# A change to a kernel

A Trainium2 kernel in raw Bass. Each change is traced through the code before it is run; then its result is given, and at the end why.

## The inputs

From the reference program:

~~~python
kernel_name = 'mk_prb_d1_jaxref_r4_d8c6cd'
~~~

The reference program's inputs, by name, type and shape:

~~~text
L0_attn_x: float32 [8, 1024, 256]
L0_attn_in_proj_w: float32 [1160, 256]
L0_attn_conv_w: float32 [640, 4]
L0_attn_conv_b: float32 [640]
L0_attn_dt_bias: float32 [8]
L0_attn_lambda_base: float32 [8, 32]
L0_attn_theta_base: float32 [8, 32]
L0_attn_theta_w1: float32 [256, 48]
L0_attn_theta_w2: float32 [48, 256]
L0_attn_viscosity_eta: float32 [8, 32]
L0_attn_D: float32 [8]
L0_attn_norm_w: float32 [512]
L0_attn_out_proj_w: float32 [256, 512]
L0_ffn_router_w: float32 [256, 8]
L0_ffn_router_b: float32 [8]
L0_ffn_expert_w: float32 [8, 256, 256]
L0_ffn_expert_b: float32 [8, 256]
~~~

## The kernel

This version passes the check below. Parts that the changes do not touch are left out, as marked.

~~~python
import concourse.bass as bass
from concourse import mybir
from contextlib import ExitStack
import math
F32 = mybir.dt.float32
I32 = mybir.dt.int32
ALU = mybir.AluOpType
ACT = mybir.ActivationFunctionType
AX_X = mybir.AxisListType.X
P = 128
BATCH, SEQ, D_MODEL = 8, 1024, 256
TOKENS = BATCH * SEQ
KT = D_MODEL // P
D_INNER, HEADS, HEADDIM, NBLK, LORA, D_CONV = 512, 8, 64, 32, 48, 4
PAIRS = HEADS // 2
# ... lines 16 to 19 left out
MT = 256
TPM = MT // P
CH = 64
CPT, CPM = P // CH, MT // CH
MPS = SEQ // MT
# ... lines 25 to 31 left out
LEVELS = int(math.log2(CH))
TRIG = TWO_PI * (1.0 - 2.0 ** -22)
CONST, _at = {}, 0
for _n, _w in (("ident", P), ("causal", P), ("before", P), ("ones", P), ("restart", MT), ("tilestart", TILES * EXPERTS),
               ("first", EXPERTS), ("slot", SLOT_TILES), ("quarter", 1), ("halfpi", 1), ("minushalf", 8), ("ownhead", 2)):
# ... lines 37 to 44 left out
def mixer_and_experts(nc, x, const, halvings, cols, w_in, w_small, w_lora1, w_lora2, w_out, rows, w_exp, b_exp, out):
    ctx = ExitStack()
    with ctx:
        def sb(name, shape, dt=F32):
            return ctx.enter_context(nc.sbuf_tensor(name, shape, dt))
# ... lines 50 to 99 left out
        ident = k("ident")
# ... lines 101 to 125 left out
        with nc.Block() as block:
            @block.sync
            def _(sp):
                for dst, src in ((cst[:, :], const), (col[:, :], cols), (win[:, :, :], w_in), (wsm[:, :, :], w_small),
# ... lines 130 to 132 left out
                    sp.dma_start(dst, src).then_inc(weights_in, 16)
# ... lines 134 to 140 left out
            def _(dve):
                with dve.Fori(0, HALF) as i:
                    for b in range(2):
# ... lines 144 to 154 left out
                        nc.vector.tensor_scalar(veps[:, :], mv[:, :, 1], LN_EPS, None, ALU.add).then_inc(a_veps, 1)
# ... lines 156 to 160 left out
                        for t in range(GROUP):
                            nc.vector.tensor_scalar(a_xn[b][:, t, :], a_in[b][:, t, :], rstd[b][:, t:t + 1], shift[b][:, t:t + 1],
                                                    ALU.mult, ALU.add).then_inc(a_norm[b], 1)
# ... lines 164 to 166 left out
                        nc.vector.tensor_tensor(dt_tok[:, bass.ds(g * GROUP, GROUP), :], small[:, :, 0:HEADS],
                                                rowc[:, None, 0:HEADS].broadcast_to([P, GROUP, HEADS]), ALU.add).then_inc(a_read[b], 1)
                        nc.vector.tensor_tensor(logits[:, bass.ds(g * GROUP, GROUP), :], small[:, :, HEADS:],
                                                rowc[:, None, HEADS:].broadcast_to([P, GROUP, HEADS]), ALU.add).then_inc(a_read[b], 1)
# ... lines 171 to 241 left out
        with nc.Block() as block:
# ... lines 243 to 254 left out
            def _(dve):
# ... lines 256 to 274 left out
                step(nc.vector.scalar_tensor_tensor(u, u, 0.0, f4, ALU.max, ALU.add))
                step(nc.vector.tensor_reduce(t64[1], onehot, AX_X, ALU.add))
# ... lines 277 to 287 left out
                step(nc.vector.tensor_tensor_scan(incl.rearrange("p e t -> p (e t)"), k("tilestart"), counts, 0.0, ALU.mult, ALU.add))
                step(nc.vector.tensor_scalar(e8[0], incl[:, :, TILES - 1], float(P - 1), None, ALU.add))
# ... lines 290 to 292 left out
                step(nc.vector.tensor_tensor_scan(e8[2], k("ones")[:, 0:EXPERTS], e8[1], 0.0, ALU.mult, ALU.add))
# ... lines 294 to 297 left out
                step(nc.vector.tensor_tensor(f2, f2, earlier, ALU.add))
                step(nc.vector.tensor_tensor(f2, f2, over(e8[3][:, None, :], TILES, EXPERTS), ALU.add))
                step(nc.vector.tensor_tensor(f2, f2, onehot, ALU.mult))
                step(nc.vector.tensor_reduce(t64[3], f2, AX_X, ALU.add))
# ... lines 302 to 304 left out
                step(nc.vector.tensor_reduce(ends, ge, AX_X, ALU.add))
# ... lines 306 to 310 left out
                step(nc.vector.scalar_tensor_tensor(lam_rows[:, 0], lam_rows[:, 1], (math.pi / 2) ** 2, lam_rows[:, 0], ALU.mult, ALU.add))
# ... lines 312 to 330 left out
            def _(pe):
                pe.wait_ge(rv, 18)
                flat = onehot.rearrange("p t e -> p (t e)")
                nc.tensor.matmul(bank(3), k("before"), flat, start=True, stop=True).then_inc(rp, 1)
                nc.tensor.matmul(bank(2), k("ones"), flat, start=True, stop=True).then_inc(rp, 1)
                dt_flat = dt_tok[:, :, :].rearrange("p t h -> p (t h)")
                for n in range(4):
                    last = nc.tensor.transpose(bank(4)[:, n * P:(n + 1) * P], dt_flat[:, n * P:(n + 1) * P], ident)
# ... lines 339 to 355 left out
        with nc.Block() as block:
# ... lines 357 to 363 left out
            def _(pe):
                with pe.Fori(0, E_HALF) as i:
                    for b in range(2):
                        pe.wait_ge(e_loaded[b], 16 * i + 16)
                        pe.wait_ge(e_evac[b], i)
                        for t in range(GROUP):
                            for kt in range(KT):
                                last = nc.tensor.transpose(e_T[b][:, kt, t * P:(t + 1) * P], e_in[b][:, t, kt * P:(kt + 1) * P], ident)
# ... lines 372 to 396 left out
            def _(dve):
                with dve.Fori(0, E_HALF) as i:
                    for b in range(2):
                        dve.wait_ge(e_mm[b], i + 1)
                        dve.wait_ge(e_stored[b], 16 * i)
                        for t in range(GROUP):
                            e = dve.value_load(tile_expert[0:1, bass.ds((2 * i + b) * GROUP + t, 1)], min_val=0, max_val=EXPERTS - 1)
                            nc.vector.tensor_tensor(e_out[b][:, t, :], e_Y[b][:, t // 2, (t % 2) * D_MODEL:(t % 2 + 1) * D_MODEL],
                                                    b8[:, bass.ds(e, 1), :].rearrange("p o d -> p (o d)"), ALU.add).then_inc(e_added[b], 1)
# ... lines 406 to 410 left out
        c_in = [r_tokens.take(PAIRS, MT) for _ in range(2)]
        c_own = [r_tokens.take(PAIRS, MT) for _ in range(2)]
        grow = [r_tokens.take(PAIRS, MT) for _ in range(2)]
        b_up = [r_tokens.take(PAIRS, MT) for _ in range(2)]
# ... lines 415 to 417 left out
        end_dec = sb("end_dec", [P, CPM, PAIRS])
        head_dec = [sb(f"head_dec{b}", [P, CPM, PAIRS * 2]) for b in range(2)]
# ... lines 420 to 424 left out
        zero_dec = sb("zero_dec", [P, PAIRS * 2])
        cb_part = sb("cb_part", [P, 2, MT])[:, :, :]
        hidden = sb("hidden", [LORA + 1, MT])
        b_tok = [r_tiles.take(PAIRS, P) for _ in range(2)]
# ... lines 429 to 435 stand in the diff
        level_e, level_b, level_c = ([v[1][:, :, n * P:(n + 1) * P] for n in range(2)] for v in (b_up, c_in, c_own))
        x_tile = [sb(f"x_tile{b}", [P, D_MODEL]) for b in range(2)]
        e_tile = [sb(f"e_tile{b}", [P, D_MODEL]) for b in range(2)]
        o_tile = [sb(f"o_tile{b}", [P, D_MODEL]) for b in range(2)]
        e_index = [sb(f"e_index{b}", [P, 1], I32) for b in range(2)]
        ms = [sb(f"ms{b}", [P, 1]) for b in range(2)]
        rms = [sb(f"rms{b}", [P, 1]) for b in range(2)]
        bank_a, bank_b, bank_t, bank_u = bank(0), bank(1), bank(2), bank(3)
        bank_s, bank_y, bank_o = pst[2], bank(6), bank(7)
        made = {n: sem(n) for n in (
            "xproj", "zproj", "thproj",
            "xturned",
            "bturned", "scored", "yout", "oproj",
            "upd",
            "xevac", "zevac",
            "lamsq", "lamd",
            "silu", "xd",
            "trig", "negd", "expd",
            "bevac", "squared",
            "fabs",
            "halo", "convd",
            "clipped", "rsum", "psum", "rounded",
            "xdt",
            "grown", "bup", "wavedec", "cwave", "cin", "dwave", "cown",
# ... lines 460 to 477 left out
        m_ready, m_zero, table_in, bc_out = sem("m_ready"), sem("m_zero"), sem("table_in"), sem("bc_out")
# ... lines 479 to 481 left out
        def two_ago(m, halved, per):
            if halved:
                return per * m
            return per * (m - 1) if not (isinstance(m, int) and m == 0) else 0
        def reference(v, ch, level):
            half = CH >> (level + 1)
            blocks = v[:, :, ch * P:(ch + 1) * P].rearrange("p q (n w) -> p q n w", w=2 * half)
            return [blocks[:, q] for q in range(PAIRS)], [blocks[:, q, :, half - 1:half].broadcast_to([P, P // (2 * half), 2 * half]) for q in range(PAIRS)]
        def sync_mixer(sp, halved):
            def load(i, j, first=False):
                m, b = MPS * i + j, j % 2
                if not first:
                    sp.wait_ge(s["zproj"], two_ago(m, halved, 2))
                    sp.wait_ge(s["lamdt"], two_ago(m, halved, 1))
                    sp.wait_ge(s["angle"], two_ago(m, halved, 1))
# ... lines 497 to 502 left out
            def replicate(i, j):
# ... lines 504 to 506 left out
                sp.wait_ge(s["silu"], m + 1)
# ... lines 508 to 520 left out
            def body(i, js, last):
                for j in js:
                    left = MPS - 1 - j if last else MPS
                    for ch in range(TPM):
                        load_x(i, j, ch)
                    if left >= 3:
                        load(i, j + 3)
                    store(i, j, 0)
                    if left >= 2:
# ... lines 530 to 554 left out
        def tensor_mixer(pe, halved):
            def parity(j):
                return 0 if halved else j % 2
            def project(dst, n, b):
                for kt in range(KT):
                    last = nc.tensor.matmul(dst, win[:, kt, n * P:(n + 1) * P], xn_in[b][:, kt, :], start=(kt == 0), stop=(kt == KT - 1))
                return last
# ... lines 562 to 568 stand in the diff
                project(bank_b[:, MT:], 3, b).then_inc(s["xproj"], 1)
                pe.wait_ge(s["xevac"], 3 * m + 1)
                project(bank_a[:, 0:MT], 4, b)
                for kt in range(KT):
                    last = nc.tensor.matmul(bank_a[0:LORA, MT:], wl1[:, kt, :], xn_in[b][:, kt, :], start=(kt == 0), stop=(kt == KT - 1))
                last.then_inc(s["xproj"], 1)
            def front_theta(i, j):
                m = MPS * i + j
                pe.wait_ge(s["xevac"], 3 * m + 3)
                for q in range(PAIRS):
                    dst = (bank_b, bank_a)[q // 2][:, (q % 2) * MT:(q % 2 + 1) * MT]
# ... lines 580 to 612 stand in the diff
                        ln, lb = LEVELS * t + level, level % 2
                        pe.wait_ge(s["lmasked"], 2 * ((LEVELS + 1) * t + level))
                        if level < LEVELS:
                            pe.wait_ge(s["lbdec"], ln + 1)
                            pe.wait_ge(s["lcdec"], ln + 1)
                        for e in range(2):
                            part = slice(e * HEADDIM, (e + 1) * HEADDIM)
                            for q in range(PAIRS):
                                lhs, rhs = (level_b[lb][part, q, :], level_c[lb][part, q, :]) if level < LEVELS else (wave[part, q, here], c_own[b][part, q, here])
# ... lines 622 to 626 left out
                for q in range(PAIRS):
                    for e in range(2):
                        part = slice(e * HEADDIM, (e + 1) * HEADDIM)
                        last = nc.tensor.matmul(bank_s[:, e, q * P:(q + 1) * P], grow[b][part, q, here], c_own[b][part, q, here], start=True, stop=True)
                        if q == PAIRS - 1:
                            last.then_inc(s["scored"], 1)
            def back_update(i, j, ch, c):
                b, t = parity(j), (MPS * i + j) * TPM + ch
                u, rows_c = CPT * t + c, slice(c * CH, (c + 1) * CH)
                pe.wait_ge(s["bevac"], t + 1)
                pe.wait_ge(s["stated"], 2 * u)
                for q in range(PAIRS):
                    last = nc.tensor.matmul(bank_u[:, q * P:(q + 1) * P], b_tok[ch][rows_c, q, :], x_dt[j % 2][rows_c, ch, q * P:(q + 1) * P], start=True, stop=True)
                last.then_inc(s["upd"], 1)
            def back_y(i, j, ch):
                b, t = parity(j), (MPS * i + j) * TPM + ch
                pe.wait_ge(s["masked"], 2 * t + 2)
                pe.wait_ge(s["cin"], MPS * i + j + 1)
                pe.wait_ge(s["gated"], t)
                pe.wait_ge(s["statein"], CPT * t + 1)
                for q in range(PAIRS):
                    dst = bank_y[:, q * P:(q + 1) * P]
                    for e in range(2):
                        nc.tensor.matmul(dst[e * HEADDIM:(e + 1) * HEADDIM, :], x_dt[j % 2][:, ch, q * P + e * HEADDIM:q * P + (e + 1) * HEADDIM],
# ... lines 651 to 657 stand in the diff
                t = (MPS * i + j) * TPM + ch
                pe.wait_ge(s["gsum"], t + 1)
                pe.wait_ge(s["final"], t)
                for q in range(PAIRS):
                    nc.tensor.matmul(bank_o[:, 0:D_MODEL], g[ch][:, q, :], wout[:, q, :], start=(q == 0), stop=(q == PAIRS - 1))
                pe.wait_ge(s["squared"], t + 1)
                for q in range(PAIRS):
                    last = nc.tensor.matmul(bank_o[:, D_MODEL:D_MODEL + 1], gsq[:, q, :], k("ones")[:, 0:1], start=(q == 0), stop=(q == PAIRS - 1))
                last.then_inc(s["oproj"], 1)
# ... lines 667 to 688 stand in the diff
            if halved:
                with pe.Fori(0, BATCH) as i:
                    for j in range(MPS):
                        front_x(i, j)
                        front_theta(i, j)
# ... lines 694 to 699 stand in the diff
                            back_y(i, j, ch)
                            back_out(i, j, ch)
# ... lines 702 to 711 stand in the diff
        def scalar_mixer(act, halved):
            epos = grow[1] if halved else decay
            def parity(j):
                return 0 if halved else j % 2
            def front_x(i, j):
                m, b = MPS * i + j, j % 2
                act.wait_ge(s["convd"], 15 * m)
                act.wait_ge(s["halo"], m)
                for n, (dst, w) in enumerate(((bank_a, 2), (bank_b, 2), (bank_a, 1))):
                    act.wait_ge(s["xproj"], 3 * m + n + 1)
                    src = dst[:, 0:w * MT].rearrange("p (n t) -> p n t", n=w)
                    nc.scalar.activation(x_pre[b][:, 2 * n:2 * n + w, D_CONV - 1:], src, ACT.Copy)
                    for d in range(w):
                        ct = 2 * n + d
                        last = nc.scalar.activation(conv[:, ct, :], src[:, d, :], ACT.Identity, bias=c("conv_b", ct),
                                                    scale=c("conv_w", ct * D_CONV + D_CONV - 1))
                    if n == 2:
                        act.wait_ge(s["thproj"], 2 * m)
                        last = nc.scalar.activation(hidden[0:LORA, :], bank_a[0:LORA, MT:], ACT.Tanh)
                    last.then_inc(s["xevac"], 1)
            def front_z(i, j):
                m, b = MPS * i + j, j % 2
                act.wait_ge(s["gated"], two_ago(m, halved, TPM))
                act.wait_ge(s["xskip"], m)
                for h, src in enumerate((bank_b, bank_a)):
                    act.wait_ge(s["zproj"], 2 * m + h + 1)
                    nc.scalar.activation(z_gate[b][:, 2 * h:2 * h + 2, :], src.rearrange("p (n t) -> p n t", n=2), ACT.Silu).then_inc(s["zevac"], 1)
            def front_lambda(i, j):
                m = MPS * i + j
                act.wait_ge(s["clipped"], 2 * m + 2)
                act.wait_ge(s["rsum"], 4 * m)
                if halved:
                    act.wait_ge(s["cquad"], m)
                nc.scalar.activation(lam, theta, ACT.Square, scale=TWO_PI).then_inc(s["lamsq"], 1)
                act.wait_ge(s["lamsq"], m + 1)
                for q in range(PAIRS):
                    last = nc.scalar.activation(lam[:, q, :], lam[:, q, :], ACT.Identity, bias=c("lb", q), scale=c("eta", q))
                last.then_inc(s["lamd"], 1)
            def front_silu(i, j):
# ... lines 751 to 755 left out
                nc.scalar.activation(xbc, conv, ACT.Silu).then_inc(s["silu"], 1)
            def front_skip(i, j):
                m, b = MPS * i + j, j % 2
                act.wait_ge(s["silu"], m + 1)
                act.wait_ge(s["gsum"], two_ago(m, halved, TPM))
                for q in range(PAIRS):
                    last = nc.scalar.activation(x_skip[b][:, q, :], xbc[:, q, :], ACT.Copy, scale=c("D", q))
                last.then_inc(s["xd"], 1)
# ... lines 764 to 773 left out
            def front_exp(i, j):
                m = MPS * i + j
                act.wait_ge(s["rsum"], 4 * (m + 1))
                act.wait_ge(s["wavedec"], m)
                act.wait_ge(s["quaddec"], m)
                act.wait_ge(s["cquad"], m)
                act.wait_ge(s["cin"], m)
                act.wait_ge(s["headdec"], m)
                if halved:
                    act.wait_ge(s["stated"], 2 * CPM * m)
                nc.scalar.activation(eneg, decay, ACT.Exp, scale=-1.0)
                nc.scalar.activation(end_dec[:, :, :], decay.rearrange("p q (c t) -> p c q t", c=CPM)[:, :, :, CH - 1], ACT.Exp, scale=-1.0).then_inc(s["negd"], 1)
                if halved:
                    act.wait_ge(s["tail"], m + 1)
                    nc.scalar.activation(epos, epos, ACT.Exp).then_inc(s["expd"], 1)
                else:
                    act.wait_ge(s["negd"], m + 1)
                    nc.scalar.activation(epos, decay, ACT.Exp).then_inc(s["expd"], 1)
            def back_b(i, j, ch):
                t = (MPS * i + j) * TPM + ch
                act.wait_ge(s["bturned"], t + 1)
                act.wait_ge(s["upd"], CPT * (t - 1 if ch else t))
                nc.scalar.activation(b_tok[ch].rearrange("p q s -> p (q s)"), bank_t, ACT.Copy).then_inc(s["bevac"], 1)
# ... lines 797 to 801 left out
            def back_square(i, j, ch):
                t = (MPS * i + j) * TPM + ch
                act.wait_ge(s["gsum"], t + 1)
                act.wait_ge(s["oproj"], t)
                nc.scalar.activation(gsq, g[ch], ACT.Square).then_inc(s["squared"], 1)
# ... lines 807 to 825 stand in the diff
            act.wait_ge(m_ready, 2)
            if halved:
                with act.Fori(0, BATCH) as i:
                    for j in range(MPS):
                        front_x(i, j)
                        front_lambda(i, j)
                        front_silu(i, j)
                        front_z(i, j)
                        front_trig(i, j)
                        front_skip(i, j)
                        front_exp(i, j)
                        for ch in range(TPM):
                            back_b(i, j, ch)
                            back_levels(i, j, ch)
                            back_square(i, j, ch)
            else:
# ... lines 842 to 853 stand in the diff
                body(BATCH - 1, range(MPS), True)
        def vector_mixer(dve, halved):
            epos = grow[1] if halved else decay
            wave_dec, quad_dec = (theta, lam) if halved else (wave, quad)
            def parity(j):
                return 0 if halved else j % 2
            def front_halo(i, j):
                m, b = MPS * i + j, j % 2
                dst = x_pre[b][:, :, 0:D_CONV - 1]
                if j % MPS == 0:
                    nc.vector.memset(dst, 0.0).then_inc(s["halo"], 1)
                else:
                    dve.wait_ge(s["xevac"], 3 * m)
                    nc.vector.tensor_copy(dst, x_pre[1 - b][:, :, MT:]).then_inc(s["halo"], 1)
            def front_conv(i, j):
# ... lines 869 to 871 left out
                for tap in range(D_CONV - 1):
                    for ct in range(XBC_T):
                        if tap:
                            dve.wait_ge(s["convd"], 15 * m + (tap - 1) * XBC_T + ct + 1)
                        nc.vector.scalar_tensor_tensor(conv[:, ct, :], x_pre[b][:, ct, tap:tap + MT], c("conv_w", ct * D_CONV + tap),
                                                       conv[:, ct, :], ALU.mult, ALU.add).then_inc(s["convd"], 1)
            def front_clip(i, j):
# ... lines 879 to 883 left out
                for h, src in enumerate((bank_b, bank_a)):
                    dve.wait_ge(s["thproj"], 2 * m + h + 1)
                    nc.vector.tensor_scalar(theta[:, 2 * h:2 * h + 2, :], src.rearrange("p (n t) -> p n t", n=2), 0.25, -0.25,
                                            ALU.min, ALU.max).then_inc(s["clipped"], 1)
            def front_sums(i, j):
                m = MPS * i + j
                dve.wait_ge(s["lamdt"], m + 1)
                dve.wait_ge(s["expd"], m)
                dve.wait_ge(s["grown"], m)
                dve.wait_ge(s["quadgrow"], m)
                for q in range(PAIRS):
                    nc.vector.tensor_tensor_scan(decay[:, q, :], k("restart"), lam[:, q, :], 0.0, ALU.mult, ALU.add).then_inc(s["rsum"], 1)
                dve.wait_ge(s["angle"], m + 1)
                dve.wait_ge(s["fracd"], m)
                dve.wait_ge(s["bup"], 4 * m)
                for q in range(PAIRS):
                    start = k("quarter") if j % MPS == 0 else frac[:, q, MT - 1:MT]
                    nc.vector.tensor_tensor_scan(phase[:, q, :], expand(k("ones")[:, 0:1], MT), theta[:, q, :], start, ALU.mult, ALU.add).then_inc(s["psum"], 1)
                dve.wait_ge(s["psum"], 4 * (m + 1))
                dve.wait_ge(s["cown"], m)
                nc.vector.tensor_scalar(whole, phase, ROUND, -ROUND, ALU.add, ALU.add).then_inc(s["rounded"], 1)
            def front_xdt(i, j):
                m, b = MPS * i + j, j % 2
                dve.wait_ge(s["upd"], two_ago(m, halved, CPM))
                dve.wait_ge(s["yout"], two_ago(m, halved, TPM))
                for ch in range(TPM):
                    dve.wait_ge(s["xturned"], TPM * m + ch + 1)
                    dt_col = dt_tok[:, bass.ds(m * TPM + ch, 1), :].rearrange("p o h -> p (o h)")[:, :, None]
                    nc.vector.tensor_tensor(x_dt[b][:, ch, :].rearrange("p (h d) -> p h d", h=HEADS), bank_t.rearrange("p (h d) -> p h d", h=HEADS),
                                            dt_col.broadcast_to([P, HEADS, HEADDIM]), ALU.mult).then_inc(s["xdt"], 1)
            def front_bc(i, j):
                m, b = MPS * i + j, parity(j)
                both = [P, PAIRS, MT]
                if halved:
                    by_chunk = [v.rearrange("p q (c t) -> p (q c) t", c=CPM) for v in (epos, decay)]
                    dve.wait_ge(s["quadgrow"], m)
                    dve.wait_ge(s["rsum"], 4 * (m + 1))
                    nc.vector.tensor_tensor(by_chunk[0], by_chunk[1], by_chunk[1][:, :, CH - 1:CH].broadcast_to([P, PAIRS * CPM, CH]), ALU.subtract).then_inc(s["tail"], 1)
                dve.wait_ge(s["trig"], m + 1)
                dve.wait_ge(s["expd"], m + 1)
                dve.wait_ge(s["yout"], two_ago(m, halved, TPM))
# ... lines 925 to 929 left out
                nc.vector.tensor_tensor(c_in[b], rep[:, 2:3, :].broadcast_to(both), wave_dec, ALU.mult).then_inc(s["cwave"], 1)
            def front_sum(i, j):
                m, b = MPS * i + j, parity(j)
# ... lines 933 to 937 left out
                for c in range(CPM):
                    here = slice(c * CH, (c + 1) * CH)
                    nc.vector.scalar_tensor_tensor(b_up[b][:, :, here], grow[b][:, :, here], rep[:, 0, (c + 1) * CH - 1:(c + 1) * CH], quad_grow[:, :, here],
                                                   ALU.mult, ALU.subtract).then_inc(s["bup"], 1)
                dve.wait_ge(s["cquad"], m + 1)
                dve.wait_ge(s["cwave"], m + 1)
                nc.vector.tensor_tensor(c_in[b], c_in[b], eneg, ALU.add).then_inc(s["cin"], 1)
                dve.wait_ge(s["dquad"], m + 1)
                dve.wait_ge(s["dwave"], m + 1)
                nc.vector.tensor_tensor(c_own[b], c_own[b], quad if halved else quad_dec, ALU.add).then_inc(s["cown"], 1)
            def back_levels(i, j, ch):
                m, t = MPS * i + j, (MPS * i + j) * TPM + ch
                here = slice(ch * P, (ch + 1) * P)
                over_pairs = [P, PAIRS, P]
                dve.wait_ge(s["cown"], m + 1)
                def apart(level):
                    ln, dst = LEVELS * t + level, level_e[level % 2]
# ... lines 955 to 961 left out
                    for q in range(PAIRS):
                        last = nc.vector.tensor_tensor(dst[:, q, :].rearrange("p (n w) -> p n w", w=CH >> level), own[q], ref[q], ALU.subtract)
                    last.then_inc(s["apart"], 1)
                    dve.wait_ge(s["apart"], ln + 1)
                    nc.vector.tensor_tensor(dst, dst, level_signs[:, level:level + 1, :].broadcast_to(over_pairs), ALU.mult).then_inc(s["signed"], 1)
                def add(level):
                    ln = (LEVELS + 1) * t + level
                    mask = level_masks[:, level:level + 1, :].broadcast_to(over_pairs)
                    for h in range(2):
                        dve.wait_ge(s["lscored"], 2 * ln + h + 1)
                        src, dst = bank_s[:, h, :].rearrange("p (h t) -> p h t", h=4), att[ch][:, 4 * h:4 * h + 4, :]
                        if level == 0:
                            nc.vector.tensor_tensor(dst, src, mask, ALU.mult).then_inc(s["lmasked"], 1)
                        else:
# ... lines 976 to 978 left out
                            last = nc.vector.tensor_tensor(dst, dst, part_att, ALU.add).then_inc(s["lsum"], 1)
# ... lines 980 to 982 left out
                dve.wait_ge(s["yout"], t - 1 if ch else t)
                apart(0)
                for level in range(LEVELS + 1):
                    if level + 1 < LEVELS:
                        apart(level + 1)
                    if level < LEVELS:
# ... lines 989 to 991 left out
                        nc.vector.tensor_tensor(level_c[level % 2], c_own[0][:, :, here], level_e[level % 2], ALU.mult).then_inc(s["lcdec"], 1)
                    add(level)
            def back_mask(i, j, ch):
                t = (MPS * i + j) * TPM + ch
                dve.wait_ge(s["yout"], t - 1 if ch else t)
# ... lines 997 to 1000 left out
            def back_state(i, j, ch, c):
                u = ((MPS * i + j) * TPM + ch) * CPT + c
                dve.wait_ge(s["upd"], u + 1)
                dve.wait_ge(s["statein"], u)
                for e in range(2):
                    part = slice(e * HEADDIM, (e + 1) * HEADDIM)
# ... lines 1007 to 1015 stand in the diff
                here = slice(ch * P, (ch + 1) * P)
                dve.wait_ge(s["yout"], t + 1)
                dve.wait_ge(s["oproj"], t - 1 if ch else t)
                dve.wait_ge(s["squared"], t - 1 if ch else t)
                nc.vector.tensor_tensor(g[ch], bank_y.rearrange("p (q t) -> p q t", q=PAIRS), z_gate[b][:, :, here], ALU.mult).then_inc(s["gated"], 1)
                dve.wait_ge(s["gated"], t + 1)
                nc.vector.tensor_tensor(g[ch], g[ch], x_skip[b][:, :, here], ALU.add).then_inc(s["gsum"], 1)
            def back_ms(i, j, ch):
# ... lines 1024 to 1027 left out
                nc.vector.scalar_tensor_tensor(x_tile[ch][:, :], e_tile[ch][:, :], gate_col, x_tile[ch][:, :], ALU.mult, ALU.add).then_inc(s["xplus"], 1)
                dve.wait_ge(s["oproj"], t + 1)
                dve.wait_ge(s["rmsd"], t - 1 if ch else t)
                nc.vector.tensor_scalar(ms[ch][:, :], bank_o[:, D_MODEL:D_MODEL + 1], 1.0 / D_INNER, RMS_EPS, ALU.mult, ALU.add).then_inc(s["meansq"], 1)
            def back_final(i, j, ch):
                n, t = MPS * i + j, (MPS * i + j) * TPM + ch
                dve.wait_ge(s["rmsd"], t + 1)
                dve.wait_ge(s["xplus"], t + 1)
                dve.wait_ge(o_stored[ch], 16 * n)
                nc.vector.scalar_tensor_tensor(o_tile[ch][:, :], bank_o[:, 0:D_MODEL], rms[ch][:, :], x_tile[ch][:, :], ALU.mult, ALU.add).then_inc(s["final"], 1)
# ... lines 1038 to 1070 stand in the diff
                    for j in range(MPS):
                        front_halo(i, j)
                        front_clip(i, j)
                        front_conv(i, j)
                        front_sums(i, j)
                        front_xdt(i, j)
                        front_bc(i, j)
                        front_sum(i, j)
                        for ch in range(TPM):
                            back_levels(i, j, ch)
                            for part in range(CPT):
                                back_state(i, j, ch, part)
# ... lines 1083 to 1085 left out
            else:
# ... lines 1087 to 1089 left out
                front_sums(0, 0)
                front_xdt(0, 0)
# ... lines 1092 to 1096 left out
                front_sums(0, 1)
# ... lines 1098 to 1100 left out
        def gpsimd_mixer(pool, halved):
            epos = grow[1] if halved else decay
            wave_dec, quad_dec = (theta, lam) if halved else (wave, quad)
            def parity(j):
                return 0 if halved else j % 2
# ... lines 1106 to 1117 left out
            def front_head(i, j):
                m, b = MPS * i + j, j % 2
                shape = [P, CPM * PAIRS, 2]
                pool.wait_ge(s["negd"], m + 1)
                nc.gpsimd.tensor_tensor(head_dec[b][:, :, :].rearrange("p c (q e) -> p (c q) e", e=2), end_dec[:, :, :].rearrange("p c q -> p (c q)")[:, :, None].broadcast_to(shape),
                                        k("ownhead")[:, None, :].broadcast_to(shape), ALU.mult).then_inc(s["headdec"], 1)
            def front_skip(i, j):
                m, b = MPS * i + j, j % 2
                pool.wait_ge(s["zevac"], 2 * m + 2)
                pool.wait_ge(s["xd"], m + 1)
                nc.gpsimd.tensor_tensor(x_skip[b], x_skip[b], z_gate[b], ALU.mult).then_inc(s["xskip"], 1)
            def front_cb(i, j):
# ... lines 1130 to 1137 left out
                nc.gpsimd.tensor_tensor(im, im, cb_part[:, 0, :], ALU.add).then_inc(s["cb"], 1)
# ... lines 1139 to 1145 left out
            def front_products(i, j):
                m = MPS * i + j
                both = [P, PAIRS, MT]
                b_ends = rep[:, 1, :].rearrange("p (c t) -> p c t", c=CPM)[:, None, :, CH - 1:CH]
                by_chunk = quad_grow.rearrange("p q (c t) -> p q c t", c=CPM)
                pool.wait_ge(s["quadgrow"], m + 1)
                nc.gpsimd.tensor_tensor(by_chunk, by_chunk, b_ends.broadcast_to([P, PAIRS, CPM, CH]), ALU.mult).then_inc(s["bquad"], 1)
# ... lines 1153 to 1159 left out
            def back_levels(i, j, ch):
                m, t = MPS * i + j, (MPS * i + j) * TPM + ch
                here = slice(ch * P, (ch + 1) * P)
                pool.wait_ge(s["cown"], m + 1)
                pool.wait_ge(s["cin"], m + 1)
                for level in range(LEVELS):
                    pool.wait_ge(s["lexpd"], LEVELS * t + level + 1)
                    pool.wait_ge(s["lscored"], 2 * ((LEVELS + 1) * t + max(level - 1, 0)))
                    nc.gpsimd.tensor_tensor(level_b[level % 2], wave[:, :, here], level_e[level % 2], ALU.mult).then_inc(s["lbdec"], 1)
# ... lines 1169 to 1180 stand in the diff
                    by = None
                else:
                    by = head_dec[b][:, ch * CPT + c, :]
                own = k("ownhead")[:, None, :, None] if by is None else by.rearrange("p (q e) -> p q e", e=2)[:, :, :, None]
                nc.gpsimd.tensor_tensor(dst, state[:, :, None, :].broadcast_to(shape), own.broadcast_to(shape), ALU.mult).then_inc(s["statein"], 1)
            def back_gather(i, j, ch):
                n, t = MPS * i + j, (MPS * i + j) * TPM + ch
                pool.wait_ge(s["xplus"], TPM * n)
                pool.wait_ge(e_loaded2[ch], 16 * n)
                pool.sem_inc(passed, 1)
                nc.gpsimd.tensor_copy(e_index[ch][:, :], slot_of[:, bass.ds(t, 1)]).then_inc(s["eidx"], 1)
                pool.wait_ge(s["eidx"], t + 1)
                pool.sem_inc(passed, 1)
                pool.indirect_dma_start(e_tile[ch][:, :], None, expert_d, bass.IndirectOffsetOnAxis(ap=e_index[ch][:, :], axis=0)).then_inc(e_loaded2[ch], 16)
# ... lines 1195 to 1197 left out
                pool.wait_ge(s["final"], t)
                nc.gpsimd.tensor_tensor(rms[ch][:, :], ms[ch][:, :], k("minushalf")[:, 0:1], ALU.pow).then_inc(s["rmsd"], 1)
            def body(i, js, last):
# ... lines 1201 to 1212 stand in the diff
                    back_state(i, j, 1, 0)
                    if left >= 2:
                        front_dt(i, j + 2)
                    back_rms(i, j, 0)
                    back_state(i, j, 1, 1)
                    if left >= 1:
                        front_skip(i, j + 1)
# ... lines 1220 to 1226 stand in the diff
                with pool.Fori(0, BATCH) as i:
                    for j in range(MPS):
                        front_dt(i, j)
                        front_cb(i, j)
                        front_frac(i, j)
                        front_skip(i, j)
# ... lines 1233 to 1235 left out
                        for ch in range(TPM):
                            back_gather(i, j, ch)
                            back_levels(i, j, ch)
                            for part in range(CPT):
                                back_state(i, j, ch, part)
                            back_rms(i, j, ch)
            else:
# ... lines 1243 to 1254 stand in the diff
        with nc.Block() as block:
            @block.sync
            def _(sp):
# ... lines 1258 to 1291 left out
def kernel(**inputs):
# ... lines 1293 to 1300 left out
    put("ident", row == colm)
    put("causal", (row <= colm) & (row // CH == colm // CH))
    put("before", row < colm)
    put("ones", 1.0)
    put("restart", (np.arange(MT) % CH != 0)[None, :])
# ... lines 1306 to 1314 left out
    for level in range(LEVELS):
        half = CH >> (level + 1)
# ... lines 1317 to 1349 left out
~~~

## The check

Each version is built for the chip and then run in the instruction-level simulator with its race detector on. The run must end, and the outputs must be finite and agree with the reference within bounds. A version can fail by a data race, a semaphore race, a deadlock, NaN or inf, wrong values, a read of memory that it has not written, or a refusal by the build. The simulator fills memory that was never written with NaN and refuses most reads of bytes that still belong to an earlier tile. The race detector takes semaphore waits and drains, with what follows from them, as order. Queue order serves between TensorE's matmuls and transposes, except in the row-tile case below; on another engine it does not order a compute instruction's write after an earlier compute instruction's read, whatever the distance. It also counts as data races, when nothing orders them, two engines on one PSUM bank and 32-partition quadrant, reads included; two matmuls from different row tiles of one tiling mode into one bank and quadrant; and two Pool instructions in which different Q7 cores both read or both write the same 16 partitions, the cores being counted from each operand's start partition. A wait on an engine's compute instruction covers its earlier compute instructions. Most reads of SBUF or PSUM bytes last written under another tensor's name are refused, padding included.

## Change 1, to the kernel above

~~~diff
--- before.py
+++ after.py
@@ -429,7 +429,7 @@
         att = [r_tiles.take(HEADS, P) for _ in range(2)]
         g = [r_tiles.take(PAIRS, P) for _ in range(2)]
         gsq = r_tiles.take(PAIRS, P)
-        state_in = [sb(f"state_in{b}", [P, PAIRS, P]) for b in range(2)]
+        state_in = [sb(f"state_in{b}", [P, PAIRS, P]) for b in range(CPM)]
         state = sb("state", [P, PAIRS, HEADDIM])
         level_signs, level_masks = r_mixer.take(LEVELS, P), r_tiles.take(LEVELS + 1, P)
         part_att = conv[:, 0:2, :].rearrange("p n (a t) -> p (n a) t", a=2)
@@ -562,7 +562,8 @@
             def front_x(i, j):
                 m, n, b = MPS * i + j, 2 * i + j // 2, j % 2
                 pe.wait_ge(xn_loaded[b], 16 * n + 16)
-                pe.wait_ge(s["zevac"], 2 * m)
+                if not (isinstance(m, int) and m < 2):
+                    pe.wait_ge(s["zevac"], two_ago(m, halved, 2))
                 project(bank_a[:, 0:MT], 0, b)
                 project(bank_a[:, MT:], 1, b).then_inc(s["xproj"], 1)
                 project(bank_b[:, 0:MT], 2, b)
@@ -580,33 +581,32 @@
                     last = nc.tensor.matmul(dst, wl2[:, q * P:(q + 1) * P], hidden[:, :], start=True, stop=True)
                     if q % 2:
                         last.then_inc(s["thproj"], 1)
-            def front_z(i, j):
+            def front_z(i, j, ahead=0):
                 m, b = MPS * i + j, j % 2
                 for h, dst in enumerate((bank_b, bank_a)):
-                    pe.wait_ge(s["clipped"], 2 * m + h + 1)
+                    pe.wait_ge(s["clipped"], 2 * (m + ahead) + h + 1)
                     project(dst[:, 0:MT], XBC_T + 2 * h, b)
                     project(dst[:, MT:], XBC_T + 2 * h + 1, b).then_inc(s["zproj"], 1)
             def front_turn(i, j):
                 m = MPS * i + j
                 pe.wait_ge(s["silu"], m + 1)
-                if halved:
-                    pe.wait_ge(s["bevac"], TPM * m)
-                elif not (isinstance(m, int) and m == 0):
-                    pe.wait_ge(s["bevac"], TPM * (m - 1) + 1)
+                pe.wait_ge(s["bevac"], TPM * m)
                 for ch in range(TPM):
                     pe.wait_ge(s["xdt"], TPM * m + ch)
                     for q in range(PAIRS):
                         last = nc.tensor.transpose(bank_t[:, q * P:(q + 1) * P], xbc[:, q, ch * P:(ch + 1) * P], ident)
                     last.then_inc(s["xturned"], 1)
-            def back_scores(i, j, ch, turned=1):
+            def back_turn(i, j, ch):
+                m, b, t = MPS * i + j, parity(j), (MPS * i + j) * TPM + ch
+                pe.wait_ge(s["bup"], 4 * (m + 1))
+                pe.wait_ge(s["xdt"], TPM * (m + 1))
+                pe.wait_ge(s["bevac"], t)
+                for q in range(PAIRS):
+                    last = nc.tensor.transpose(bank_t[:, q * P:(q + 1) * P], b_up[b][:, q, ch * P:(ch + 1) * P], ident)
+                last.then_inc(s["bturned"], 1)
+            def back_scores(i, j, ch):
                 m, b, t = MPS * i + j, parity(j), (MPS * i + j) * TPM + ch
                 here = slice(ch * P, (ch + 1) * P)
-                pe.wait_ge(s["bup"], 4 * (m + 1))
-                pe.wait_ge(s["xdt"], TPM * (m + turned))
-                pe.wait_ge(s["bevac"], t)
-                for q in range(PAIRS):
-                    last = nc.tensor.transpose(bank_t[:, q * P:(q + 1) * P], b_up[b][:, q, here], ident)
-                last.then_inc(s["bturned"], 1)
                 pe.wait_ge(s["cown"], m + 1)
                 if halved:
                     for level in range(LEVELS + 1):
@@ -651,7 +651,7 @@
                                          att[ch][:, e * PAIRS + q, :], start=True, stop=False, skip_group_check=True)
                     for n in range(CPT):
                         here = slice(n * CH, (n + 1) * CH)
-                        last = nc.tensor.matmul(dst[:, here], state_in[n][:, q, :], c_in[b][:, q, ch * P + n * CH:ch * P + (n + 1) * CH],
+                        last = nc.tensor.matmul(dst[:, here], state_in[ch * CPT + n][:, q, :], c_in[b][:, q, ch * P + n * CH:ch * P + (n + 1) * CH],
                                                 start=False, stop=True, skip_group_check=True)
                 last.then_inc(s["yout"], 1)
             def back_out(i, j, ch):
@@ -667,22 +667,24 @@
             def body(i, js, last):
                 for j in js:
                     left = MPS - 1 - j if last else MPS
+                    back_turn(i, j, 0)
+                    if left >= 2:
+                        front_x(i, j + 2)
+                    back_update(i, j, 0, 0)
+                    back_scores(i, j, 0)
+                    if left >= 2:
+                        front_theta(i, j + 2)
+                    back_update(i, j, 0, 1)
+                    back_turn(i, j, 1)
+                    back_scores(i, j, 1)
+                    back_update(i, j, 1, 0)
+                    back_y(i, j, 0)
                     if left >= 1:
-                        front_z(i, j + 1)
-                    back_scores(i, j, 0)
-                    back_update(i, j, 0, 0)
+                        front_z(i, j + 1, min(left - 1, 1))
+                    back_update(i, j, 1, 1)
+                    back_out(i, j, 0)
                     if left >= 1:
                         front_turn(i, j + 1)
-                    if left >= 2:
-                        front_x(i, j + 2)
-                    back_update(i, j, 0, 1)
-                    if left >= 2:
-                        front_theta(i, j + 2)
-                    back_scores(i, j, 1, 2 if left >= 1 else 1)
-                    back_y(i, j, 0)
-                    back_update(i, j, 1, 0)
-                    back_update(i, j, 1, 1)
-                    back_out(i, j, 0)
                     back_y(i, j, 1)
                     back_out(i, j, 1)
             pe.wait_ge(m_ready, 2)
@@ -694,6 +696,7 @@
                         front_z(i, j)
                         front_turn(i, j)
                         for ch in range(TPM):
+                            back_turn(i, j, ch)
                             back_scores(i, j, ch)
                             for part in range(CPT):
                                 back_update(i, j, ch, part)
@@ -702,10 +705,10 @@
             else:
                 front_x(0, 0)
                 front_theta(0, 0)
-                front_z(0, 0)
-                front_turn(0, 0)
                 front_x(0, 1)
                 front_theta(0, 1)
+                front_z(0, 0, 1)
+                front_turn(0, 0)
                 with pe.Fori(0, BATCH - 1) as i:
                     body(i, range(MPS), False)
                 body(BATCH - 1, range(MPS), True)
@@ -807,19 +810,20 @@
             def body(i, js, last):
                 for j in js:
                     left = MPS - 1 - j if last else MPS
+                    back_b(i, j, 0)
+                    if left >= 2:
+                        front_x(i, j + 2)
                     if left >= 1:
                         front_trig(i, j + 1)
+                        front_exp(i, j + 1)
+                    if left >= 2:
+                        front_lambda(i, j + 2)
+                    back_b(i, j, 1)
+                    if left >= 1:
                         front_z(i, j + 1)
-                    back_b(i, j, 0)
+                    back_square(i, j, 0)
                     if left >= 1:
                         front_skip(i, j + 1)
-                        front_exp(i, j + 1)
-                    if left >= 2:
-                        front_x(i, j + 2)
-                    back_b(i, j, 1)
-                    if left >= 2:
-                        front_lambda(i, j + 2)
-                    back_square(i, j, 0)
                     if left >= 2:
                         front_silu(i, j + 2)
                     back_square(i, j, 1)
@@ -842,12 +846,12 @@
                 front_x(0, 0)
                 front_lambda(0, 0)
                 front_silu(0, 0)
-                front_z(0, 0)
                 front_trig(0, 0)
                 front_skip(0, 0)
                 front_exp(0, 0)
                 front_x(0, 1)
                 front_lambda(0, 1)
+                front_z(0, 0)
                 front_silu(0, 1)
                 with act.Fori(0, BATCH - 1) as i:
                     body(i, range(MPS), False)
@@ -1007,9 +1011,9 @@
                     new = bank_u[part, :].rearrange("p (q d) -> p q d", q=PAIRS)[:, :, part]
                     if halved:
                         for q in range(PAIRS):
-                            last = nc.vector.scalar_tensor_tensor(state[part, q, :], state_in[c][part, q, part], end_dec[part, ch * CPT + c, q:q + 1], new[:, q, :], ALU.mult, ALU.add)
+                            last = nc.vector.scalar_tensor_tensor(state[part, q, :], state_in[ch * CPT + c][part, q, part], end_dec[part, ch * CPT + c, q:q + 1], new[:, q, :], ALU.mult, ALU.add)
                     else:
-                        last = nc.vector.tensor_tensor(state[part, :, :], new, state_in[c][part, :, part], ALU.add)
+                        last = nc.vector.tensor_tensor(state[part, :, :], new, state_in[ch * CPT + c][part, :, part], ALU.add)
                     last.then_inc(s["stated"], 1)
             def back_gate(i, j, ch):
                 b, t = j % 2, (MPS * i + j) * TPM + ch
@@ -1038,33 +1042,33 @@
             def body(i, js, last):
                 for j in js:
                     left = MPS - 1 - j if last else MPS
+                    back_state(i, j, 0, 0)
                     back_mask(i, j, 0)
-                    back_state(i, j, 0, 0)
                     if left >= 1:
-                        front_xdt(i, j + 1)
                         front_bc(i, j + 1)
-                    back_state(i, j, 0, 1)
                     if left >= 2:
                         front_clip(i, j + 2)
+                    back_state(i, j, 0, 1)
                     back_mask(i, j, 1)
+                    back_state(i, j, 1, 0)
                     back_gate(i, j, 0)
-                    back_state(i, j, 1, 0)
                     if left >= 1:
                         front_sum(i, j + 1)
                     if left >= 2:
                         front_halo(i, j + 2)
                         front_conv(i, j + 2)
                     back_state(i, j, 1, 1)
+                    if left >= 1:
+                        front_xdt(i, j + 1)
                     back_ms(i, j, 0)
+                    if left >= 2:
+                        front_sums(i, j + 2)
                     back_gate(i, j, 1)
                     back_final(i, j, 0)
-                    if left >= 2:
-                        front_sums(i, j + 2)
                     back_ms(i, j, 1)
                     back_final(i, j, 1)
             nc.vector.memset(hidden[32:LORA + 1, :], 1.0).then_inc(m_ready, 1)
             nc.vector.memset(state_in[0][:, :, :], 0.0).then_inc(m_zero, 1)
-            nc.vector.memset(state_in[1][:, :, :], 0.0).then_inc(m_zero, 1)
             if halved:
                 dve.wait_ge(table_in, 32)
                 with dve.Fori(0, BATCH) as i:
@@ -1169,12 +1173,15 @@
             def back_state(i, j, ch, c):
                 b, u = j % 2, ((MPS * i + j) * TPM + ch) * CPT + c
                 pool.wait_ge(s["stated"], 2 * u + 2)
+                t = (MPS * i + j) * TPM + ch
                 if c:
-                    pool.wait_ge(s["yout"], (MPS * i + j) * TPM + ch + 1)
-                else:
-                    pool.wait_ge(s["yout"], (MPS * i + j) * TPM + ch)
+                    pool.wait_ge(s["yout"], t)
+                elif not (j == 0 and ch == 0):
+                    pool.wait_ge(s["yout"], t - 1)
+                elif not isinstance(i, int):
+                    pool.wait_ge(s["yout"], t)
                 shape = [P, PAIRS, 2, HEADDIM]
-                dst = state_in[1 - c][:, :, :].rearrange("p q (e d) -> p q e d", e=2)
+                dst = state_in[(ch * CPT + c + 1) % CPM][:, :, :].rearrange("p q (e d) -> p q e d", e=2)
                 if j == MPS - 1 and ch == TPM - 1 and c == CPT - 1:
                     by = zero_dec[:, :]
                 elif halved:
@@ -1201,12 +1208,12 @@
                 for j in js:
                     left = MPS - 1 - j if last else MPS
                     back_state(i, j, 0, 0)
+                    back_gather(i, j, 0)
+                    back_gather(i, j, 1)
                     if left >= 1:
                         front_head(i, j + 1)
                         front_bc(i, j + 1)
                     back_state(i, j, 0, 1)
-                    back_gather(i, j, 0)
-                    back_gather(i, j, 1)
                     if left >= 1:
                         front_cb(i, j + 1)
                         front_products(i, j + 1)
@@ -1220,7 +1227,7 @@
                     if left >= 2:
                         front_frac(i, j + 2)
                     back_rms(i, j, 1)
-            pool.wait_ge(m_zero, 2)
+            pool.wait_ge(m_zero, 1)
             nc.gpsimd.memset(zero_dec[:, :], 0.0).then_inc(m_ready, 1)
             pool.wait_ge(m_ready, 2)
             if halved:
@@ -1243,12 +1250,12 @@
                 front_dt(0, 0)
                 front_cb(0, 0)
                 front_frac(0, 0)
-                front_skip(0, 0)
                 front_head(0, 0)
                 front_bc(0, 0)
                 front_products(0, 0)
                 front_dt(0, 1)
                 front_frac(0, 1)
+                front_skip(0, 0)
                 with pool.Fori(0, BATCH - 1) as i:
                     body(i, range(MPS), False)
                 body(BATCH - 1, range(MPS), True)
~~~

### Trace

1. Hunks in diff order.
- state_in grows from 2 tensors to CPM = 4.
- PE front_x: the wait on zevac becomes two_ago(m, halved, 2), and is skipped for integer m < 2. Banks a and b.
- PE front_z gains `ahead`, which raises the clipped target. front_turn always waits bevac TPM*m. The transposes of b_up leave back_scores for a new back_turn (bank_t).
- back_y reads state_in[ch*CPT+n].
- PE body is reordered. The halved loop gains back_turn. The PE prologue becomes x0, theta0, x1, theta1, z0 (ahead 1), turn0.
- ACT body and prologue are reordered: z0 now follows lambda1.
- DVE back_state reads state_in[ch*CPT+c]. DVE body is reordered, with front_xdt late. One memset of state_in is dropped. The DVE `else` prologue has no hunk.
- Pool back_state has new yout waits and the ring slot (ch*CPT+c+1)%CPM. Pool body moves the gathers. The m_zero target is 1. The prologue moves front_skip.

2. Space. Each state_in tensor is PAIRS*P*4 = 4*128*4 = 2048 bytes per partition, so growth is 4096 bytes. The total cannot be formed from the printed lines.

3. state_in ring: is every slot written before it is read? With u = 2t+c, slot u%4 is read and slot (u+1)%4 is written. Slot 0 is zeroed by the memset. Slots 1, 2 and 3 are first written by Pool at u = 0, 1, 2, over all partitions and all of [PAIRS, 2, HEADDIM]. back_y at t=0 reads slots 0 and 1 and waits statein 1. At t=1 it reads slots 2 and 3 and waits statein 3, which is u=2. DVE at u waits statein u. First reads are covered.

4. state_in ring: can Pool overwrite too early? Writing at u reuses the slot that served u-3. For c=1, u-3 = 2t-2 belongs to t-1, so yout t is needed, and that is what is waited. For c=0, u-3 = 2t-3 belongs to t-2, so yout t-1 is needed. At i=7 (integer), j=0, ch=0 both `elif` arms fail and nothing is waited. There t=56 and yout 55 is needed. Pool's preceding back_state, t=55 and c=1, already executed `pool.wait_ge(s["yout"], t)` with 55. In the Fori trips at j=0, ch=0 the target is the stricter 8i, met by back_y(t-1), which precedes the new update on PE. DVE's own read at u-3 precedes stated 2u+2. The ring holds.

5. bank_t. Order on PE in the body: back_turn(m,0), back_turn(m,1), front_turn(m+1). front_turn(m+1) waits bevac 2(m+1), so both copies are out. back_turn(m,0) waits xdt 2(m+1), so both x reads are out. DVE issues front_xdt(m+1) after back_state(1,1), and PE issues turn(m+1) after update(1,1), so these agree. bank_t is ordered.

6. Banks a and b in steady state. PE order is x(m+2), theta(m+2), z(m+1). x(m+2) waits zevac 2(m+1), which is z(m) evacuated. z(m+1) with ahead=1 waits clipped 2(m+2)+1 and +2, which are the reads of theta(m+2). In the last batch j=2 has left=1, hence ahead 0 and no x or theta in between. That is consistent.

7. Banks a and b in the prologue. The PE queue now reads
`front_x(0, 0)`, `front_theta(0, 0)`, `front_x(0, 1)`, `front_theta(0, 1)`, `front_z(0, 0, 1)`.
theta(0) writes bank_b for q=0,1 and bank_a for q=2,3, giving thproj 1 and 2. The reader is DVE: `dve.wait_ge(s["thproj"], 2 * m + h + 1)`, then tensor_scalar out of bank_b and next bank_a, incrementing clipped. What makes front_x(0,1) wait for those reads? Its first lines are `pe.wait_ge(xn_loaded[b], 16 * n + 16)` with n=0, b=1, then the guard `if not (isinstance(m, int) and m < 2)`, which is false at m=1. `project(bank_a[:, 0:MT], 0, b)` follows at once. Before the change front_z(0,0) stood between and waited clipped 1 and 2, and zevac 2 was waited too. Both are gone.

8. Could another wait supply that order? The last PE wait before theta(0) is xevac 3, from ACT, and it precedes thproj itself, so it cannot cover clip(0). xn_loaded[1] signals an input DMA. The prologue's load lines are left out, but `load` shows no wait on clipped, and its waits on zproj, lamdt and angle are two_ago(1) = 0 and are skipped with `first`. The next PE wait, xevac 3*1+1 = 4, comes after four projections have already written bank_a and bank_b. So the DVE reads of banks a and b for m=0 and the PE writes for m=1 are unordered, on the same banks and all four quadrants. The PSUM page of the Trainium skill has TensorE write against VectorE read on one bank × quadrant as a collision. The theta data of m=0 can be overwritten as well.

9. Prologue progress. front_z(0,0,1) waits clipped 3, which only front_clip(0,1) on DVE gives. DVE's untouched prologue has three hidden lines before front_sums(0,0), then front_xdt(0,0), then five hidden lines, then front_sums(0,1). Halo, clip and conv of (0,0) are needed before xdt(0,0): sums reads theta, and xturned needs silu, which needs conv. They fill the three hidden lines, so clip(0,1) stands after front_xdt(0,0). That xdt waits `s["xturned"]` 1, from front_turn(0,0), queued on PE behind front_z(0,0,1). The cycle is PE z0 → DVE clip1 → DVE xdt0 → PE turn0 → PE z0, a hang in the non-halved path. It rests on that count of hidden lines.

10. The halved path. front_x waits zevac 2m, and z sits between theta and the next x, so neither fault appears there. Which path the inputs select is in omitted lines; the body reordering serves the non-halved one.

11. Weighing. In the non-halved path two faults stand. The unordered bank_a/bank_b accesses come first in time: front_x(0,1) and front_clip(0,0) both execute before PE can reach front_z(0,0,1), where the hang closes. The race exists on every schedule, since no wait links the two. The forecast is a data race on bank_a or bank_b between PE projections for m=1 and the DVE clip for m=0, with deadlock as the runner-up if the hang is reported instead.

Verdict before the run: it fails with a data race (chance of passing: 4 in 100).

### Result

The version failed with a data race.

~~~text
PsumBankConflict: PSUM bank conflict (core 0): DVE READ(ps0) and the earlier PE WRITE(ps0) both use PSUM bank 1, partitions 0-31, and nothing orders them: the earlier instruction is PE instruction #574 and engine DVE is only synchronized with PE instructions through #565.
Prior Instruction I-1992 :  PE Matmult out=[dt.float32@ps0_set+768:[[1024, 128], [1, 256]]] in=[dt.float32@r_mixer_set+1792:[[5200, 128], [1, 256]], dt.float32@win_set+384:[[2304, 128], [1, 128]]] start_tensor_calc=True stop_tensor_calc=False tile_size=(128, 128) tile_position=(0, 0) 
Current Instruction I-6463 : DVE TensorScalarPtr wait:S[thproj]>=1 out=[dt.float32@r_tokens_set:[[16384, 128], [1, 512]]] in=[dt.float32@ps0_set+512:[[1024, 128], [1, 512]], 0.25, -0.25] op0=AluOpType.min reverse0=False op1=AluOpType.max reverse1=False apply_transpose=False is_tensor_scalar_addr=False is_scalar_tensor_tensor=False is_tensor_tensor_scan=False negate_second_output=False  update:S[clipped]++1
~~~

## Trying a fix

Steps 7 and 8 found it. `ps0_set+768` is `bank_b[:, MT:]` (bank 1), written by `project(bank_b[:, MT:], 3, b)` of `front_x(0, 1)`; the DVE read at `+512`, waiting `thproj` 1, is `front_clip(0, 0)`. A repair must order that reuse and avoid step 9's likely hang.

~~~diff
--- before.py
+++ after.py
@@ -563,6 +563,6 @@
                 m, n, b = MPS * i + j, 2 * i + j // 2, j % 2
                 pe.wait_ge(xn_loaded[b], 16 * n + 16)
-                if not (isinstance(m, int) and m < 2):
-                    pe.wait_ge(s["zevac"], two_ago(m, halved, 2))
+                pe.wait_ge(s["clipped"], 2 * m)
+                pe.wait_ge(s["zevac"], 2 if isinstance(m, int) and m == 1 else two_ago(m, halved, 2))
                 project(bank_a[:, 0:MT], 0, b)
                 project(bank_a[:, MT:], 1, b).then_inc(s["xproj"], 1)
@@ -706,8 +706,8 @@
                 front_x(0, 0)
                 front_theta(0, 0)
+                front_z(0, 0)
+                front_turn(0, 0)
                 front_x(0, 1)
                 front_theta(0, 1)
-                front_z(0, 0, 1)
-                front_turn(0, 0)
                 with pe.Fori(0, BATCH - 1) as i:
                     body(i, range(MPS), False)
@@ -720,4 +720,5 @@
                 m, b = MPS * i + j, j % 2
                 act.wait_ge(s["convd"], 15 * m)
+                act.wait_ge(s["silu"], m)
                 act.wait_ge(s["halo"], m)
                 for n, (dst, w) in enumerate(((bank_a, 2), (bank_b, 2), (bank_a, 1))):
@@ -847,4 +848,5 @@
                 front_lambda(0, 0)
                 front_silu(0, 0)
+                front_z(0, 0)
                 front_trig(0, 0)
                 front_skip(0, 0)
@@ -852,5 +854,4 @@
                 front_x(0, 1)
                 front_lambda(0, 1)
-                front_z(0, 0)
                 front_silu(0, 1)
                 with act.Fori(0, BATCH - 1) as i:
~~~

With `front_z(0, 0)` early on both engines, `front_x(0, 1)` waits `clipped` 2 and `zevac` 2, and `front_x` at m=2 waits `clipped` 4, so every reuse of both banks is ordered and the prologue cycle is gone. The added `silu` wait orders ACT's rewrite of `conv` at m=2 after `front_silu(0, 1)`, since `front_turn(i, j + 1)` now comes later. The reordered body stays; a race behind its left-out waits is the main risk. Chance of passing: 73 in 100.

The patched version passed the check.

The run confirms that the patched version passes in the simulator; it was not run on a chip. The patch cures the fault. It gives up the change's new prologue order on PE and ACT: on PE, `front_z(0, 0)` and `front_turn(0, 0)` stand again before `front_x(0, 1)`, and on ACT `front_z(0, 0)` stands again before `front_trig(0, 0)`. The Pool prologue and the reordered bodies stay. The new `clipped` wait repeats the waits of `front_z(0, 0)` at m=1 and adds nothing from m=3 on. At m=2 it is the only printed PE wait before `front_x(0, 2)` that names the clip of m=1; whether the `bup` wait in `back_turn(0, 0, 0)` already covers that clip rests on left-out DVE lines. The `silu` wait was not tested alone, and the prologue cycle rests on left-out DVE lines.

## Why change 1 failed

The rule is stated by the message and by the PSUM page of the Trainium skill: two engines may not be on one bank and quadrant at once. By that page a chip would be harmed too if the two accesses overlap in time, with `PSUM_COLLISION` and wrong read data. Without an overlap, a PE write that lands first still leaves projections of m=1 where the DVE expects theta of m=0.

Before the change, `front_z(0, 0)` stood between the two users and waited for both DVE reads, and the wait for `zevac` 2 covered the ACT reads that followed.

The trace in hindsight. The forecast was right. Step 7 decided it and step 8 excluded other waits; the message confirms the pair and settles that the race is reported first.

Step 9's hang rests on a guess about left-out DVE lines. It was not run; in the patched version `front_z(0, 0)` no longer waits for the clip of m=1, so that cycle cannot form.

Step 11 counts two faults and misses a likely third, not run. In the new ACT body `front_x(i, j + 2)` writes `conv` before `front_skip(i, j + 1)` waits for `silu` m+2, so at m=0 the read of `conv` by `front_silu(0, 1)` has no printed wait behind it before `front_x(0, 2)`. In later bodies the `squared` wait in PE's `back_out(i, j, 1)` covers that read, and the `xproj` wait passes the order back to ACT. The patched version adds `act.wait_ge(s["silu"], m)`.

To carry over. When a stage is moved out from between two users of a PSUM bank, or a guard skips a wait in the prologue, list the waits that left with it and check that each later write, on the first trips too, is still ordered after the earlier reads. Do the same for an SBUF buffer such as `conv` when the block carrying its wait moves later.
